# Semaphore waits in the GpSimd constant-setup sequence of a recommendation-model kernel

A Trainium2 kernel in raw Bass, reviewed for correctness before it was run.

## The reference

~~~python
import numpy as np
import jax
import jax.numpy as jnp
def _softmax(x, axis=-1):
    return jax.nn.softmax(x, axis=axis)
def _gelu(x):
    return jax.nn.gelu(x, approximate=True)
def _silu(x):
    return jax.nn.silu(x)
def _sigmoid(x):
    return jax.nn.sigmoid(x)
def _layernorm(x, axis=-1, eps=1e-05):
    m = jnp.mean(x, axis=axis, keepdims=True)
    v = jnp.var(x, axis=axis, keepdims=True)
    return (x - m) / jnp.sqrt(v + eps)
def _scatter_add(tgt, idx, src, axis=0):
    return tgt.at[idx].add(src)
def _segment_sum(src, seg, n):
    return jax.ops.segment_sum(src, seg, n)
kernel_name = 'mk_rec_standalone_d1_rec_r8_9b014a'
def setup_inputs(seed: int=0):
    np.random.seed(seed)
    _w = jnp.asarray
    def _rec_inputs():
        import jax
        import jax.numpy as jnp
        _rk = jax.random.key(seed)
        r_dense_x = -0.00142785 + 1.00275 * jax.random.normal(jax.random.fold_in(_rk, 1), (2048, 13), jnp.float32)
        r_indices = jax.random.randint(jax.random.fold_in(_rk, 2), (26, 2048, 20), 0, 12500, jnp.int32)
        return (r_dense_x, r_indices)
    r_dense_x, r_indices = _rec_inputs()
    def _L0_rec_setup():
        import jax, jax.numpy as jnp
        import numpy as np
        T_TABLES, N_ROWS, M_SPA = (26, 12500, 64)
        BATCH, L_POOL = (512, 20)
        LN_BOT = [13, 512, 256, 64]
        LN_TOP = [415, 512, 256, 1]
        def _mlp_params(key, ln):
            ws, bs = ([], [])
            for i, (n, m) in enumerate(zip(ln[:-1], ln[1:])):
                kw, kb = jax.random.split(jax.random.fold_in(key, i))
                ws.append((jax.random.normal(kw, (m, n), dtype=jnp.float32) * np.sqrt(2.0 / (m + n))).astype(jnp.float32))
                bs.append((jax.random.normal(kb, (m,), dtype=jnp.float32) * np.sqrt(1.0 / m)).astype(jnp.float32))
            return (ws, bs)
        def _mlp(x, params, sigmoid_last):
            n = len(params)
            for i, (w, b) in enumerate(params):
                x = x @ w.T + b
                x = jax.nn.sigmoid(x) if sigmoid_last and i == n - 1 else jax.nn.relu(x)
            return x
        def _forward(dense_x, tables, indices, bot, top):
            x = _mlp(dense_x, bot, sigmoid_last=False)
            pooled = jax.vmap(lambda tab, ix: jnp.take(tab, ix, axis=0).sum(axis=1))(tables, indices)
            Tcat = jnp.concatenate([x[:, None, :], jnp.transpose(pooled, (1, 0, 2))], axis=1)
            Z = jnp.einsum('bim,bjm->bij', Tcat, Tcat)
            ni = T_TABLES + 1
            li, lj = jnp.tril_indices(ni, k=-1)
            R = jnp.concatenate([x, Z[:, li, lj]], axis=1)
            return _mlp(R, top, sigmoid_last=True)
        key = jax.random.key(seed)
        k_x, k_i, k_t, k_bot, k_top = jax.random.split(key, 5)
        inp = {}
        inp['dense_x'] = jax.random.normal(k_x, (BATCH, LN_BOT[0]), dtype=jnp.float32)
        inp['indices'] = jax.random.randint(k_i, (T_TABLES, BATCH, L_POOL), 0, N_ROWS, dtype=jnp.int64)
        bound = np.sqrt(1.0 / N_ROWS)
        inp['tables'] = jax.random.uniform(k_t, (T_TABLES, N_ROWS, M_SPA), dtype=jnp.float32, minval=-bound, maxval=bound)
        wb, bb = _mlp_params(k_bot, LN_BOT)
        wt, bt = _mlp_params(k_top, LN_TOP)
        for i in range(3):
            inp[f'w_bot{i}'], inp[f'b_bot{i}'] = (wb[i], bb[i])
            inp[f'w_top{i}'], inp[f'b_top{i}'] = (wt[i], bt[i])
        return inp
    _L0_rec_all = _L0_rec_setup()
    _L0_rec_in = {k: v for k, v in _L0_rec_all.items() if k in ('tables', 'w_bot0', 'b_bot0', 'w_bot1', 'b_bot1', 'w_bot2', 'b_bot2', 'w_top0', 'b_top0', 'w_top1', 'b_top1', 'w_top2', 'b_top2')}
    del _L0_rec_all
    return {'r_dense_x': r_dense_x, 'r_indices': r_indices, 'L0_rec_tables': _L0_rec_in['tables'], 'L0_rec_w_bot0': _L0_rec_in['w_bot0'], 'L0_rec_b_bot0': _L0_rec_in['b_bot0'], 'L0_rec_w_bot1': _L0_rec_in['w_bot1'], 'L0_rec_b_bot1': _L0_rec_in['b_bot1'], 'L0_rec_w_bot2': _L0_rec_in['w_bot2'], 'L0_rec_b_bot2': _L0_rec_in['b_bot2'], 'L0_rec_w_top0': _L0_rec_in['w_top0'], 'L0_rec_b_top0': _L0_rec_in['b_top0'], 'L0_rec_w_top1': _L0_rec_in['w_top1'], 'L0_rec_b_top1': _L0_rec_in['b_top1'], 'L0_rec_w_top2': _L0_rec_in['w_top2'], 'L0_rec_b_top2': _L0_rec_in['b_top2']}
def reference(r_dense_x, r_indices, L0_rec_tables, L0_rec_w_bot0, L0_rec_b_bot0, L0_rec_w_bot1, L0_rec_b_bot1, L0_rec_w_bot2, L0_rec_b_bot2, L0_rec_w_top0, L0_rec_b_top0, L0_rec_w_top1, L0_rec_b_top1, L0_rec_w_top2, L0_rec_b_top2):
    import jax
    import jax.numpy as jnp
    def _L0_rec_ref(dense_x, indices, tables, w_bot0, b_bot0, w_bot1, b_bot1, w_bot2, b_bot2, w_top0, b_top0, w_top1, b_top1, w_top2, b_top2):
        import jax, jax.numpy as jnp
        import numpy as np
        T_TABLES, N_ROWS, M_SPA = (26, 12500, 64)
        BATCH, L_POOL = (512, 20)
        LN_BOT = [13, 512, 256, 64]
        LN_TOP = [415, 512, 256, 1]
        def _mlp_params(key, ln):
            ws, bs = ([], [])
            for i, (n, m) in enumerate(zip(ln[:-1], ln[1:])):
                kw, kb = jax.random.split(jax.random.fold_in(key, i))
                ws.append((jax.random.normal(kw, (m, n), dtype=jnp.float32) * np.sqrt(2.0 / (m + n))).astype(jnp.float32))
                bs.append((jax.random.normal(kb, (m,), dtype=jnp.float32) * np.sqrt(1.0 / m)).astype(jnp.float32))
            return (ws, bs)
        def _mlp(x, params, sigmoid_last):
            n = len(params)
            for i, (w, b) in enumerate(params):
                x = x @ w.T + b
                x = jax.nn.sigmoid(x) if sigmoid_last and i == n - 1 else jax.nn.relu(x)
            return x
        def _forward(dense_x, tables, indices, bot, top):
            x = _mlp(dense_x, bot, sigmoid_last=False)
            pooled = jax.vmap(lambda tab, ix: jnp.take(tab, ix, axis=0).sum(axis=1))(tables, indices)
            Tcat = jnp.concatenate([x[:, None, :], jnp.transpose(pooled, (1, 0, 2))], axis=1)
            Z = jnp.einsum('bim,bjm->bij', Tcat, Tcat)
            ni = T_TABLES + 1
            li, lj = jnp.tril_indices(ni, k=-1)
            R = jnp.concatenate([x, Z[:, li, lj]], axis=1)
            return _mlp(R, top, sigmoid_last=True)
        bot = [(w_bot0, b_bot0), (w_bot1, b_bot1), (w_bot2, b_bot2)]
        top = [(w_top0, b_top0), (w_top1, b_top1), (w_top2, b_top2)]
        return _forward(dense_x, tables, indices, bot, top)
    y = _L0_rec_ref(r_dense_x, r_indices, L0_rec_tables, L0_rec_w_bot0, L0_rec_b_bot0, L0_rec_w_bot1, L0_rec_b_bot1, L0_rec_w_bot2, L0_rec_b_bot2, L0_rec_w_top0, L0_rec_b_top0, L0_rec_w_top1, L0_rec_b_top1, L0_rec_w_top2, L0_rec_b_top2)
    return y
_drawn_inputs = setup_inputs
def setup_inputs(seed=0):
    import zlib
    import numpy as np
    out = dict(_drawn_inputs(seed))
    spreads = {}
    factors = {'r_dense_x': 8.0,
     'L0_rec_tables': 8.0,
     'L0_rec_w_bot0': 8.0,
     'L0_rec_b_bot0': 8.0,
     'L0_rec_w_bot1': 8.0,
     'L0_rec_b_bot1': 8.0,
     'L0_rec_w_bot2': 8.0,
     'L0_rec_b_bot2': 6.787,
     'L0_rec_w_top0': 4.116,
     'L0_rec_b_top0': 54.224,
     'L0_rec_w_top1': 5.197,
     'L0_rec_b_top1': 200.0}
    for name, (base, spread) in spreads.items():
        noise = np.random.default_rng([zlib.crc32(name.encode()), seed]).standard_normal(out[name].shape)
        drawn = base * np.exp(spread * noise) if base else spread * noise
        out[name] = jnp.asarray(drawn.astype(out[name].dtype))
    for name, factor in factors.items():
        out[name] = (out[name] * factor).astype(out[name].dtype)
    return out
~~~

## The kernel before

This version failed with a data race:

~~~text
RaceCondition: Serialization hazard (Pool instruction with Q7 core 4 writing SBUF partitions 64-79 then Pool instruction with Q7 core 0 writing SBUF partitions 64-79): the earlier instruction is Pool instruction #5 and engine Pool is only synchronized with Pool instructions through #4 when the current instruction issues; two Q7 cores both reading, or both writing, the same 16 SBUF partitions at the same time can corrupt data and hang the Pool engine (seen on trn2 hardware). Make the Pool engine wait for the earlier instruction's completion before it issues the current one.
Earlier instruction:
I-481 :  PL Memset out=[dt.float32@ident_set:[[128, 128], [1, 128]]] mode=Const constant=0  update:S[const_step]++1
Current instruction:
I-483 :  PL Iota out=[dt.float32@iota_p_set+64:[[1, 64], [1, 1]]] pattern=[[0, 1]] base=0 channel_multiplier=1  update:S[const_step]++1
~~~

Parts that the change does not touch are left out, as marked.

~~~python
from contextlib import ExitStack
import concourse.bass as bass
from concourse import mybir
ALU = mybir.AluOpType
ACT = mybir.ActivationFunctionType
AX = mybir.AxisListType
F32 = mybir.dt.float32
F16 = mybir.dt.float16
BF16 = mybir.dt.bfloat16
I32 = mybir.dt.int32
U32 = mybir.dt.uint32
I16 = mybir.dt.int16
F8 = mybir.dt.float8e3
P = 128
QUAD = 32
BANK = 512
ROUND = 1.5 * 2.0 ** 23
HI_EXP = 14
LO_SHIFT = 11
COUNT_UNIT = 2.0 ** 6
EXP_UNIT = 2 ** 23
EXP_MASK = 0x7F800000
TINY = 2.0 ** -100
def build(nc, dense_x, indices, tables, w_bot, b_bot, w_top, b_top, out):
    T, B, L = indices.shape
    _, ROWS, D = tables.shape
    SLOTS = T + 1
    TG = 5
    TP = T - TG
    SPAN = -(-ROWS // P)
    COLS = -(-SPAN // 3)
    ABSENT = SPAN * P
    HALVES = 2
    HS = P // HALVES // L
    HK = HS * L
    HP = P // HALVES
    HC = HS * COLS
    GS = HALVES * HS
    GK = GS * L
    NB = BANK
    BLOCKS = B // NB
    GROUPS = -(-NB // GS)
    TAIL = NB - (GROUPS - 1) * GS
    UG = 4
    LG = 2
    SUBS = UG // LG
    UNITS = -(-GROUPS // UG)
    PAIRS = UNITS // 2
    BPAD = GROUPS * GS
    CHUNKS = 7
    CJ = SPAN // CHUNKS
    HALF = (CHUNKS + 1) // 2
# ... lines 53 to 55 left out
    BAG = P
    BAGS = B // BAG
    GB = 4
    PL = 5
    PIECES = L // PL
    assert PIECES * PL == L
    GPAIRS = -(-GB // 2)
    assert TG * BAGS == (TP - 1) * GB
    NBOT = [dense_x.shape[1]] + [w.shape[0] for w in w_bot]
    NTOP = [w_top[0].shape[1]] + [w.shape[0] for w in w_top]
    NF = NTOP[0]
    FCH = -(-NF // P)
    CHUNK_B = B // NB
    PAIR_ROW = [D + i * (i - 1) // 2 for i in range(SLOTS)]
    assert NF == PAIR_ROW[-1] + SLOTS - 1 and NTOP[3] == 1 and NBOT[3] == D
    rows_flat = tables.rearrange("t n d -> (t n) d")
    pooled_dram = nc.dram_tensor("pooled", [(TP + 1) * BLOCKS, D, NB], F32, kind="Internal").ap()
    gathered_dram = nc.dram_tensor("gathered", [GB + TG * BAGS, D, BAG], F32, kind="Internal").ap()
# ... lines 74 to 76 left out
    with ctx:
        def sem(name):
            return ctx.enter_context(nc.semaphore(name))
        weights_in = sem("weights_in")
        consts_ready = sem("consts_ready")
        const_step = sem("const_step")
        turned = sem("turned")
        unturned = sem("unturned")
# ... lines 85 to 139 left out
        def sb(stack, name, shape, dt):
            return stack.enter_context(nc.sbuf_tensor(name, shape, dt))
# ... lines 142 to 179 left out
        NI = BLOCKS * GROUPS
        idx_t = sb(loop, "idx_t", [P, NI], F32)
        scratch = sb(loop, "scratch", [P, NI], F32)
        NIP = NI + UNITS * UG - GROUPS
# ... lines 184 to 198 left out
        HG = 64
        TILES = NB // (2 * HG)
        TB = CHUNK_B * 2 * HG
# ... lines 202 to 205 left out
        ALIGN = 16
# ... lines 207 to 218 left out
        ps = ctx.enter_context(nc.psum_tensor("ps", [P, 8, BANK], F32))
# ... lines 220 to 263 left out
                    terms = []
                    for k in range(-(-K // P)):
                        kk = min(P, K - k * P)
                        terms.append((wT(k, kk, m, mm), src(k, kk, n)))
                    yield m, mm, n, terms
        bot_layers = [
            list(layer(NBOT[0], NBOT[1], lambda k, kk, m, mm: w_bot0T[:, m * P:m * P + mm],
                       lambda k, kk, n: xT[:, n * NB:(n + 1) * NB])),
            list(layer(NBOT[1], NBOT[2], lambda k, kk, m, mm: w_bot1T[:, k, m * P:m * P + mm],
                       lambda k, kk, n: h_bot0[:, n % 2, k, :])),
            list(layer(NBOT[2], NBOT[3], lambda k, kk, m, mm: w_bot2T[:, k, :],
                       lambda k, kk, n: h_bot1[:, n % 2, k, :])),
        ]
        top_layers = [
            list(layer(NF, NTOP[1], lambda k, kk, m, mm: w_top0T[0:kk, k, m * P:m * P + mm],
                       lambda k, kk, n: feats[0:kk, k, n * NB:(n + 1) * NB])),
            list(layer(NTOP[1], NTOP[2], lambda k, kk, m, mm: w_top1T[:, k, m * P:m * P + mm],
                       lambda k, kk, n: h_top0[:, n % 2, k, :])),
            list(layer(NTOP[2], 1, lambda k, kk, m, mm: w_top2T[:, k:k + 1],
                       lambda k, kk, n: h_top1[:, n % 2, k, :])),
        ]
        bot_tiles, top_tiles = (sorted(((l, *t) for l, tiles in enumerate(layers) for t in tiles),
                                       key=lambda t: t[3]) for layers in (bot_layers, top_layers))
        LEAD = len(bot_tiles) - UNITS
        assert LEAD >= 0
        TOP_STEPS = len(top_tiles) // TILES
        def needed(tiles, i):
            l, n = tiles[i][0], tiles[i][3]
            done = [j for j, t in enumerate(tiles) if t[0] == l - 1 and t[3] == n]
            return done[-1] + 1 if done else 0
        def pieces(i):
            at, j = PAIR_ROW[i], 0
            while j < i:
                n = min(i - j, P - (at + j) % P)
                yield j, n, (at + j) // P, (at + j) % P
                j += n
        products_dram = nc.dram_tensor("products", [TILES, SLOTS, SLOTS, CHUNK_B, BAG], F32, kind="Internal").ap()
        NPIECE = sum(1 for i in range(1, SLOTS) for _ in pieces(i))
        GRAMS = 8
        NGRAM = NB // GRAMS
        GW = CHUNK_B * (SLOTS - 1)
        GRAMS_PER_TILE = NGRAM // TILES
        PER_UNIT = 4
        def take_diagonals(eng, copy, b, quarters, done):
            r, half, w = b // GRAMS_PER_TILE, b % 2, b % GRAMS_PER_TILE // 2
            g0 = r * 2 * HG + half * HG + GRAMS * w
            eng.wait_ge(grams_ready, b + 1)
            src = ps[:, 2 * (b % 3):2 * (b % 3) + 2, :].rearrange("p a (x c) -> p (a x) c", c=P)
            for k in quarters:
                rows = slice(QUAD * k, QUAD * (k + 1))
                last = copy(zt[rows, 1:, g0:g0 + GRAMS].rearrange("p s x -> p x s"),
                            src[rows, :, k * (SLOTS - 1):(k + 1) * (SLOTS - 1)])
            last.then_inc(done, 1)
        def turn(pe, items, full, out):
            for i, (src, dst) in enumerate(items):
                if i >= 4 * 4 and i % 4 == 0:
                    pe.wait_ge(out, i // 4 - 3)
                kp, m = src.shape[0], src.shape[1]
                last = nc.tensor.transpose(banks[i // 4 % 4][0:m, i % 4 * P:i % 4 * P + kp], src,
                                           ident[0:kp, 0:kp])
                if i % 4 == 3 or i == len(items) - 1:
                    last.then_inc(full, 1)
            pe.wait_ge(out, -(-len(items) // 4))
        def unturn(dve, items, full, out):
            for i, (src, dst) in enumerate(items):
                if i % 4 == 0:
                    dve.wait_ge(full, i // 4 + 1)
                kp, m = src.shape[0], src.shape[1]
                last = nc.vector.tensor_copy(dst, banks[i // 4 % 4][0:m, i % 4 * P:i % 4 * P + kp])
                if i % 4 == 3 or i == len(items) - 1:
                    last.then_inc(out, 1)
        @block.sync
        def _(sp):
            def load_table(src, h):
                j = slice(0, HALF * CJ) if h == 0 else slice(HALF * CJ, SPAN)
                sp.dma_start(raw[:, j, :], src.rearrange("(p j) d -> p j d", p=P)[:, j, :]
                             ).then_inc(table_loaded[h], 16)
            def load_indices(t):
                flat = indices[t].rearrange("b l -> (b l)").rearrange("(k r) -> k r", k=BLOCKS)
                cut = (GROUPS - 1) * GK
                for h in range(HALVES):
                    sp.dma_start(idx_raw[0:GROUPS - 1, :, h * HP:h * HP + HK],
                                 flat[:, 0:cut].rearrange("k (g h r) -> h g k r", h=HALVES, r=HK)[h]
                                 ).then_inc(idx_loaded, 16)
                sp.dma_start(idx_raw[GROUPS - 1:GROUPS, :, 0:TAIL * L],
                             flat[:, cut:NB * L].rearrange("k (g r) -> g k r", g=1)).then_inc(idx_loaded, 16)
            def load_lookups(n):
                flat = indices.rearrange("t b l -> (t b) l")
                sp.dma_start(look_in[:, :, :], flat[bass.ds(n * (GB * BAG) + TP * B, GB * BAG), :].rearrange(
                    "(c p) l -> p c l", p=BAG)).then_inc(look_loaded, 16)
            def store_pooled(t, k):
                sp.wait_ge(pooled_ready, BLOCKS * t + k + 1)
                sp.dma_start(pooled_dram[BLOCKS * t + BLOCKS + k], pooled[:, :]).then_inc(pooled_stored, 16)
                sp.wait_ge(pooled_stored, 16 * (BLOCKS * t + k + 1))
                sp.sem_inc(pooled_free, 1)
            def store_bags(n):
                sp.wait_ge(bags_copied, n + 1)
                for h in range(2):
                    c = (GB - h + 1) // 2
                    dst = gathered_dram[bass.ds(n * GB + h, c, step=2), :, :]
                    sp.dma_start(dst.rearrange("c d b -> d c b"), bags_t[h * D:(h + 1) * D, 0:c, :]
                                 ).then_inc(bags_stored, 16)
                sp.wait_ge(bags_stored, 32 * n + 32)
                sp.sem_inc(bags_free, 1)
            sp.sem_inc(bags_free, 1)
            sp.sem_inc(pooled_free, 1)
            sp.wait_ge(const_step, 4)
            load_indices(0)
            with nc.allow_non_contiguous_dma(reason="small weights and biases"):
                for dst, src in weight_loads:
                    sp.dma_start(dst, src).then_inc(weights_in, 16)
                for h in range(2):
                    load_table(rows_flat[0:SPAN * P, :], h)
                for dst, src in small_top_loads:
                    sp.dma_start(dst, src).then_inc(top_in, 16)
            load_lookups(0)
            sp.wait_ge(idx_turned, 1)
            load_indices(1)
            def beside_table(t, last=False):
                sp.wait_ge(look_ready, GB * t + GB)
                load_lookups(0 if last else t + 1)
                sp.wait_ge(parts_ready, CHUNKS * t + CHUNKS)
                load_table(rows_flat[bass.ds((t + 1) * ROWS, SPAN * P), :], 0)
                load_table(rows_flat[bass.ds((t + 1) * ROWS, SPAN * P), :], 1)
                store_bags(t)
                store_pooled(t, 0)
                if not last:
                    sp.wait_ge(idx_turned, t + 2)
                    load_indices(t + 2)
                store_pooled(t, 1)
                store_pooled(t, 2)
                store_pooled(t, 3)
            with sp.Fori(0, TP - 2) as t:
                beside_table(t)
            beside_table(TP - 2, last=True)
            sp.wait_ge(parts_ready, CHUNKS * TP)
            sp.dma_start(w_top0r[:, :, :], w_top[0].rearrange("(m p) k -> p m k", p=P)).then_inc(top_in, 16)
            sp.dma_start(w_top1r[:, :, :], w_top[1].rearrange("(m p) k -> p m k", p=P)).then_inc(top_in, 16)
            store_pooled(TP - 1, 0)
            store_pooled(TP - 1, 1)
            store_bags(TP - 1)
            def load_slots(r, blocks, s0, s1):
                for half in range(2):
                    g0 = r * 2 * HG + half * HG
                    for k in blocks:
                        sp.dma_start(slots[r % 2][half * D:(half + 1) * D, k, s0:s1, :],
                                     pooled_dram.rearrange("(s k) d g -> k d s g", k=BLOCKS)[
                                         k, :, s0:s1, g0:g0 + HG]).then_inc(slots_in[r % 2], 16)
            def load_gathered(r):
                for half in range(2):
                    for k in range(CHUNK_B):
                        sp.dma_start(slots[r % 2][half * D:(half + 1) * D, k, TP + 1:SLOTS, :],
                                     gathered_dram[GB:, :, :].rearrange(
                                         "(s k r) d g -> k r d s g", k=BLOCKS, s=TG)[
                                         k, r, :, :, half * HG:(half + 1) * HG]).then_inc(slots_in[r % 2], 16)
            def move_pairs(r):
                cols = slice(r * BAG, (r + 1) * BAG)
                sp.wait_ge(diag_act, GRAMS_PER_TILE * (r + 1))
                sp.wait_ge(diag_dve, GRAMS_PER_TILE * (r + 1))
                for k in range(CHUNK_B):
                    sp.dma_start(products_dram[r].rearrange("i j k g -> k j i g")[k, :, 1:, :],
                                 zt[QUAD * k:QUAD * k + SLOTS, 1:, cols]).then_inc(products_stored, 16)
                sp.wait_ge(products_stored, 16 * CHUNK_B * (r + 1))
                for i in range(1, SLOTS):
                    for j, n, ch, p0 in pieces(i):
                        sp.dma_start(feats[p0:p0 + n, ch, r * TB:(r + 1) * TB],
                                     products_dram[r, i, j:j + n, :, :].rearrange("j k g -> j (k g)")
                                     ).then_inc(pairs_in[r], 16)
            sp.wait_ge(block_summed, BLOCKS * TP - 1)
            load_slots(0, range(BLOCKS - 2), 0, TP + 1)
            store_pooled(TP - 1, BLOCKS - 2)
            load_slots(0, [BLOCKS - 2], 0, TP + 1)
            load_slots(0, [BLOCKS - 1], 0, TP)
            load_gathered(0)
            store_pooled(TP - 1, BLOCKS - 1)
            load_slots(0, [BLOCKS - 1], TP, TP + 1)
            load_slots(1, range(BLOCKS), 0, TP + 1)
            load_gathered(1)
            for r in range(TILES):
                sp.dma_start(feats[0:D, 0, r * TB:(r + 1) * TB].rearrange("d (k g) -> d k g", k=BLOCKS),
                             pooled_dram[0:BLOCKS, :, r * BAG:(r + 1) * BAG].rearrange("k d g -> d k g")
                             ).then_inc(dense_in, 16)
            for r in range(TILES):
                if r + 2 < TILES:
                    sp.wait_ge(grams_ready, GRAMS_PER_TILE * (r + 1))
                    load_slots(r + 2, range(BLOCKS), 0, TP + 1)
                    load_gathered(r + 2)
                move_pairs(r)
            for r in range(TILES):
                sp.wait_ge(top_act, TOP_STEPS * (r + 1))
                sp.dma_start(out.rearrange("(k r g) a -> r a k g", k=BLOCKS, r=TILES)[r],
                             y[:, r * TB:(r + 1) * TB].rearrange("a (k g) -> a k g", k=BLOCKS)).then_inc(out_stored, 16)
            sp.wait_ge(out_stored, 16 * TILES)
        @block.gpsimd
        def _(pool):
            def await_alone(semaphore, value):
                pool.wait_ge(semaphore, value)
                pool.sem_inc(pool_waited, 1)
            nc.gpsimd.memset(ident[:, :], 0.0).then_inc(const_step, 1)
            for h in range(HALVES):
                nc.gpsimd.iota(iota_p[h * HP:(h + 1) * HP, :], pattern=[[0, 1]], base=0, channel_multiplier=1,
                               allow_small_or_imprecise_dtypes=True).then_inc(const_step, 1)
            nc.gpsimd.memset(idx_f, float(ABSENT)).then_inc(const_step, 1)
            pool.wait_ge(const_step, 4)
            nc.gpsimd.affine_select(out=ident[:, :], in_=ident[:, :], compare_op=ALU.not_equal, fill=1.0,
                                    base=0, pattern=[[-1, P]], channel_multiplier=1).then_inc(consts_ready, 1)
            nc.gpsimd.iota(iota_by_unit[:, :, :], pattern=[[1, P], [0, LG]], base=0, channel_multiplier=0,
                           allow_small_or_imprecise_dtypes=True).then_inc(const_step, 1)
            nc.gpsimd.iota(iota_s[:, :, :], pattern=[[1, HS], [0, LG]], base=0, channel_multiplier=0,
                           allow_small_or_imprecise_dtypes=True).then_inc(const_step, 1)
            nc.gpsimd.iota(row_base[:, :], pattern=[[ROWS, TG + 1], [0, BAGS]], base=TP * ROWS,
                           channel_multiplier=0, allow_small_or_imprecise_dtypes=True).then_inc(const_step, 1)
            nc.gpsimd.memset(bags_out[:, :, :], 0.0).then_inc(bags_zeroed, 1)
            nc.gpsimd.memset(place_next[:, :, :], 0.0).then_inc(const_step, 1)
            nc.gpsimd.tensor_scalar(iota_p[:, :], iota_p[:, :], -(L - 1) / 2, 1.0 / L,
                                    ALU.add, ALU.mult).then_inc(const_step, 1)
            pool.wait_ge(const_step, 10)
            nc.gpsimd.tensor_scalar(sample_base[:, :], iota_p[:, :], ROUND, -ROUND,
                                    ALU.add, ALU.add).then_inc(const_step, 1)
            pool.wait_ge(const_step, 9)
            nc.gpsimd.tensor_scalar(sample_mask[:, :, :], iota_s[:, :, :], sample_base[:, :], None,
                                    ALU.is_equal).then_inc(consts_ready, 1)
            def table_max(t):
                await_alone(rowmax_ready, t + 1)
                nc.gpsimd.partition_all_reduce(rowmax[:, CHUNKS + 1:CHUNKS + 2], rowmax[:, CHUNKS:CHUNKS + 1], P,
                                               bass.bass_isa.ReduceOp.max).then_inc(tabmax_ready, 1)
            def gather_piece(n, c, s):
                if s == 0:
                    await_alone(look_ready, GB * n + c + 1)
                await_alone(piece_free, PIECES * (GB * n + c) + s + 1)
                for l in range(PL):
                    nc.gpsimd.indirect_dma_start(
                        rows[:, s, l, :], None, rows_flat,
                        bass.IndirectOffsetOnAxis(ap=look[:, c, s * PL + l:s * PL + l + 1].bitcast(U32), axis=0),
                        compute_op=ALU.bypass).then_inc(gathered[s], 16)
            table_max(0)
            with pool.Fori(0, TP - 1) as t:
                for c in range(GB):
                    for s in range(PIECES):
                        gather_piece(t, c, s)
                        if (c, s) == (2, 2):
                            table_max(t + 1)
            pool.wait_ge(block_summed, BLOCKS * TP - 1)
            for q in range(2):
                nc.gpsimd.memset(slots[q][:, :, SLOTS:QUAD, :], 0.0).then_inc(pads_zeroed, 1)
        @block.tensor
        def _(pe):
            def mlp(tiles, into, mm_sem, act_sem, start=0, end=None):
                for i, (l, m, mm, n, terms) in list(enumerate(tiles))[start:end]:
                    ready = max(needed(tiles, i), i + 1 - len(into))
                    if ready > 0:
                        pe.wait_ge(act_sem, ready)
                    for k, (w, x) in enumerate(terms):
                        last = nc.tensor.matmul(into[i % len(into)][0:mm, :], w, x, start=(k == 0),
                                                stop=(k == len(terms) - 1))
                    last.then_inc(mm_sem, 1)
            def turn_indices(t, first=False):
                pe.wait_ge(idx_converted, 3 * t + 3)
                if not first:
                    pe.wait_ge(idx_copied, t)
                for k in range(BLOCKS):
                    last = nc.tensor.transpose(idx_ps[:, k * GROUPS:(k + 1) * GROUPS], idx_f[:, k, :],
                                               ident[0:GROUPS, 0:GROUPS])
                last.then_inc(idx_turned, 1)
            def turn_bags(n, done):
                pe.wait_ge(piece_free, PIECES + PIECES * done)
                for q in range(GPAIRS):
                    last = nc.tensor.transpose(bags_ps[:, q * P:(q + 1) * P],
                                               bags_out[:, 2 * q:2 * q + 2, :].rearrange("p c d -> p (c d)"),
                                               ident[:, :])
                last.then_inc(bags_turned, 1)
            def count_unit(t, k, u, first=False):
                n = UNITS * (BLOCKS * t + k) + u
                if u % 2 == 0:
                    pe.wait_ge(onehots_ready, PAIRS * (BLOCKS * t + k) + u // 2 + 1)
                if not (first and u < 2):
                    pe.wait_ge(counts_ready, n - 1)
                r = (PAIRS * k + u // 2) % 2
                for g in units_of(u):
                    x = g % UG
                    sub, lane = u % 2 * SUBS + x // LG, x % LG
                    for h in range(HALVES):
                        rows_h = slice(h * HP, h * HP + HK)
                        last = nc.tensor.matmul(unit_ps[u % 2][:, h, x * HC:(x + 1) * HC],
                                                onehot_p[rows_h, r, sub, :, lane],
                                                onehot_c[rows_h, r, sub, :, :, lane].rearrange("p c s -> p (c s)"),
                                                start=True, stop=True)
                        if g == units_of(u)[-1]:
                            last.then_inc(unit_counted, 1)
            def await_rows(t, k, j0, j1):
                n = BLOCKS * t + k
                if j0 == 0:
                    pe.wait_ge(counts_ready, UNITS * n + UNITS)
                    pe.wait_ge(acc_free, n + 1)
                for j in range(j0, j1):
                    if k == 0 and j % CJ == 0:
                        pe.wait_ge(parts_ready, CHUNKS * t + j // CJ + 1)
            def sum_rows(t, k, j):
                mm = nc.tensor.matmul(acc[k % 2][:, 0:NB], parts[:, j, :],
                                      count_bytes[k % 2][:, j % COLS, 0:NB, j // COLS],
                                      start=(j == 0), stop=(j == SPAN - 1))
                if j == SPAN - 1:
                    mm.then_inc(block_summed, 1)
                elif k == BLOCKS - 1 and j % CJ == CJ - 1:
                    mm.then_inc(chunk_used, 1)
            def phase(t, k, tn, kn, bags=False):
                for u in range(UNITS):
                    if bags and u == 6:
                        turn_bags(t, GB * t)
                    j1 = SPAN if u == UNITS - 1 else PER_UNIT * (u + 1)
                    await_rows(t, k, PER_UNIT * u, j1)
                    count_unit(tn, kn, u)
                    for j in range(PER_UNIT * u, PER_UNIT * (u + 1)):
                        sum_rows(t, k, j)
                for j in range(PER_UNIT * UNITS, SPAN):
                    sum_rows(t, k, j)
            pe.wait_ge(consts_ready, 1)
            turn_indices(0, first=True)
            pe.wait_ge(weights_in, 16 * len(weight_loads))
            turn(pe, turns, turned, unturned)
            for i in range(len(bot_tiles)):
                mlp(bot_tiles, bot_banks, bot_mm, bot_act, i, i + 1)
                if i >= LEAD:
                    count_unit(0, 0, i - LEAD, first=True)
            pe.wait_ge(bot_act, len(bot_tiles))
            pe.wait_ge(bags_zeroed, 1)
            with pe.Fori(0, TP - 1) as t:
                phase(t, 0, t, 1, bags=True)
                turn_indices(t + 1)
                phase(t, 1, t, 2)
                phase(t, 2, t, 3)
                phase(t, 3, t + 1, 0)
            for k in range(BLOCKS - 1):
                phase(TP - 1, k, TP - 1, k + 1, bags=k == 0)
            await_rows(TP - 1, BLOCKS - 1, 0, SPAN)
            for j in range(SPAN):
                sum_rows(TP - 1, BLOCKS - 1, j)
            pe.wait_ge(counts_ready, UNITS * BLOCKS * TP)
            pe.wait_ge(top_in, 16 * (len(small_top_loads) + 2))
            turn(pe, top_turns, top_turned, top_unturned)
            pe.wait_ge(acc_free, BLOCKS * TP + 2)
            pe.wait_ge(bags_copied, TP)
            pe.wait_ge(pads_zeroed, 2)
            def make_grams(r):
                loads = 2 * 2 * CHUNK_B * (r // 2 + 1) + (2 if r % 2 == 0 else 0)
                pe.wait_ge(slots_in[r % 2], 16 * loads)
                for b in range(r * GRAMS_PER_TILE, (r + 1) * GRAMS_PER_TILE):
                    half, w = b % 2, b % GRAMS_PER_TILE // 2
                    if b >= 3:
                        pe.wait_ge(diag_act, b - 2)
                        pe.wait_ge(diag_dve, b - 2)
                    tile = slots[r % 2][half * D:(half + 1) * D, :, :, :].rearrange("p k s g -> p g k s")
                    for x in range(GRAMS):
                        g = GRAMS * w + x
                        last = nc.tensor.matmul(banks[2 * (b % 3) + x // 4][:, x % 4 * P:x % 4 * P + GW],
                                                tile[:, g, :, :].rearrange("p k s -> p (k s)"),
                                                tile[:, g, :, 1:SLOTS], start=True, stop=True)
                    last.then_inc(grams_ready, 1)
            def top_mlp(r):
                pe.wait_ge(dense_in, 16 * TILES)
                pe.wait_ge(pairs_in[r], 16 * NPIECE)
                mlp(top_tiles, top_banks, top_mm, top_act, TOP_STEPS * r, TOP_STEPS * (r + 1))
            make_grams(0)
            for r in range(1, TILES):
                make_grams(r)
                top_mlp(r - 1)
            top_mlp(TILES - 1)
        @block.scalar
        def _(act):
            def activated(l, m, n, outs, biases):
                cols = slice(n * NB, (n + 1) * NB)
                return (outs[l](m, n, cols) if l < 2 else outs[l][:, cols]), biases[l][:, m:m + 1]
            def make_hi(t, q, first=False):
                c = slice(q * CJ, (q + 1) * CJ)
                if q == 0:
                    act.wait_ge(scale_ready, t + 1)
                if not first and q < CHUNKS - 1:
                    act.wait_ge(chunk_used, (CHUNKS - 1) * (t - 1) + q + 1)
                nc.scalar.activation(parts[:, c, 0:D], raw[:, c, :], ACT.Copy,
                                     scale=coef_next[:, 2:3]).then_inc(hi_ready, 1)
            def make_lo(t, q):
                c = slice(q * CJ, (q + 1) * CJ)
                act.wait_ge(diff_ready, CHUNKS * t + q + 1)
                nc.scalar.activation(parts[:, c, D:2 * D], raw[:, c, :], ACT.Copy,
                                     scale=2.0 ** LO_SHIFT).then_inc(parts_ready, 1)
            def convert_indices(t):
                act.wait_ge(idx_loaded, 48 * t + 48)
                nc.scalar.copy(idx_f[:, :, 0:TAIL * L], idx_raw[:, :, 0:TAIL * L]).then_inc(idx_converted, 1)
                for cols in (slice(TAIL * L, HK), slice(HP, HP + HK)):
                    nc.scalar.copy(idx_f[0:GROUPS - 1, :, cols], idx_raw[0:GROUPS - 1, :, cols]
                                   ).then_inc(idx_converted, 1)
            def copy_bags(n):
                act.wait_ge(bags_turned, n + 1)
                act.wait_ge(bags_free, n + 1)
                nc.scalar.copy(bags_t[:, :, :], bags_ps[:, 0:GPAIRS * BAG].rearrange("p (q b) -> p q b", b=BAG)).then_inc(bags_copied, 1)
            def unpack_unit(t, k, u):
                n = UNITS * (BLOCKS * t + k) + u
                act.wait_ge(unit_counted, HALVES * n + HALVES)
                g = len(units_of(u))
                nc.scalar.copy(
                    counts[k % 2][:, :, u * UG * GS:(u * UG + g) * GS].rearrange(
                        "p c (g h s) -> p h g c s", h=HALVES, s=HS),
                    unit_ps[u % 2][:, :, 0:g * HC].rearrange("p h (g c s) -> p h g c s", c=COLS, s=HS),
                ).then_inc(counts_ready, 1)
# ... lines 668 to 684 left out
            AHEAD = 2
# ... lines 686 to 738 left out
        def _(dve):
# ... lines 740 to 746 left out
            IDX_STEPS = 8
# ... lines 748 to 825 left out
            def onehot_pair(t, k, d, first=False):
                if not (first and d < 2):
                    dve.wait_ge(unit_counted, HALVES * (UNITS * (BLOCKS * t + k) + 2 * d - 2))
                r = (PAIRS * k + d) % 2
                whole = [P, 2 * SUBS, P, LG]
# ... lines 831 to 865 left out
            STEPS = BLOCKS * PAIRS
# ... lines 867 to 896 left out
            AHEAD = 2
# ... lines 898 to 969 left out
_INS = ["r_dense_x", "r_indices", "L0_rec_tables"] + [
    f"L0_rec_{x}_{part}{i}" for part in ("bot", "top") for i in range(3) for x in ("w", "b")]
def kernel(**inputs):
# ... lines 973 to 978 left out
    for name in _INS:
        a = _np.ascontiguousarray(inputs[name])
        arrays[f"in_{name}"] = a
        args[name] = nc.dram_tensor(f"in_{name}", a.shape, _mybir.dt.from_np(a.dtype), kind="ExternalInput").ap()
    B = args["r_dense_x"].shape[0]
    out = nc.dram_tensor("out", (B, 1), _mybir.dt.float32, kind="ExternalOutput").ap()
# ... lines 985 to 991 left out
~~~

## The change

The GpSimd block builds the kernel's constants at start-up: the identity, the partition iotas, the padded index buffer and the sample mask. One iota covers partitions 64-127 and is served there by other Q7 cores than the memsets around it. The change makes the Pool engine wait on `const_step` between the identity memset, the two half iotas and the `idx_f` memset. Two cores then never work on the same 16 partitions at once, and the rest of the kernel stays as it was.

~~~diff
--- before.py
+++ after.py
@@ -460,10 +460,12 @@
                 pool.wait_ge(semaphore, value)
                 pool.sem_inc(pool_waited, 1)
             nc.gpsimd.memset(ident[:, :], 0.0).then_inc(const_step, 1)
             for h in range(HALVES):
+                pool.wait_ge(const_step, h + 1)
                 nc.gpsimd.iota(iota_p[h * HP:(h + 1) * HP, :], pattern=[[0, 1]], base=0, channel_multiplier=1,
                                allow_small_or_imprecise_dtypes=True).then_inc(const_step, 1)
+            pool.wait_ge(const_step, HALVES + 1)
             nc.gpsimd.memset(idx_f, float(ABSENT)).then_inc(const_step, 1)
             pool.wait_ge(const_step, 4)
             nc.gpsimd.affine_select(out=ident[:, :], in_=ident[:, :], compare_op=ALU.not_equal, fill=1.0,
                                     base=0, pattern=[[-1, P]], channel_multiplier=1).then_inc(consts_ready, 1)
~~~

## The check

The check is the build for the chip, then a run in the instruction-level simulator with its race detector on. The run must end, and the outputs must be finite and agree with the reference within bounds. The ways it can end:

A. it passes
B. a data race: two accesses to the same memory (SBUF, PSUM or DRAM) that nothing orders, a PSUM bank conflict among them
C. a semaphore race: a wait that different increments can meet, or an increment or clear that is not ordered with a wait and can change what the wait sees
D. deadlock or hang: instructions wait on each other for ever, whether the build finds the cycle, the simulator stops, or the run times out
E. NaN or inf turns up in an output or on the way
F. wrong values: finite, but they differ from the reference by more than the check allows
G. a read of memory that was never written or still holds another tile's data, or an access out of bounds
H. the build refuses the kernel: no space, an operand or instruction that the hardware rules do not allow, or a check of the builder such as low-precision accumulation
I. the chip stops the program with an error

## The review, before the run

**The reported hazard.** The tool message puts core 4 of the `ident` memset and core 0 of the iota at `iota_p+64` on partitions 64-79. The Trainium skill's GPSIMD page says consecutive Pool instructions are no barrier between the Q7 cores, so a completion wait is the right remedy.

The new waits, counted:
- The `ident` memset raises `const_step` to 1. The h=0 iota waits for 1 and raises it to 2.
- The h=1 iota waits for 2, so the memset has completed. It raises the count to 3.
- `pool.wait_ge(const_step, HALVES + 1)` waits for 3, so the offset iota is done before the `idx_f` memset. That memset covers GROUPS = ceil(512/6) = 86 partitions and so reaches 64-79 again. It raises the count to 4.
- `pool.wait_ge(const_step, 4)` then precedes `affine_select`. Each new wait is met by increments already issued, so none can block.

**Later Pool instructions.** `affine_select`, `iota_by_unit`, `iota_s`, `row_base`, the `bags_out` and `place_next` memsets and the in-place `tensor_scalar` on `iota_p` all appear to start at partition 0. Their core-to-partition mapping is therefore the same. The in-place `tensor_scalar` reads the upper half that the offset iota wrote, and the wait for 4 orders that. No second core hazard shows here.

**Counts for the rest of the setup.** This is the place that deserves the least trust. After 4, the increments of `const_step` in program order are:
- `iota_by_unit`: 5
- `iota_s`: 6
- `row_base`: 7
- `place_next` memset: 8 (the `bags_out` memset goes to `bags_zeroed`, `affine_select` to `consts_ready`)
- `tensor_scalar` on `iota_p`: 9

The next line is `pool.wait_ge(const_step, 10)`. The only visible tenth increment is on the `sample_base` `tensor_scalar`, which stands after that wait in the same in-order Pool stream. Pool therefore waits for an instruction it has not issued.

The following `pool.wait_ge(const_step, 9)` guards `sample_mask`, which reads `sample_base`. The data flow calls for 9 before `sample_base` (scaled `iota_p` ready) and 10 before `sample_mask` (`sample_base` ready). The two thresholds stand the wrong way round.

**Can another engine supply the tenth?** The visible SP, PE and ACT code never increments `const_step`; SP only waits for 4. Parts of ACT and most of DVE are left out. An unordered increment there would make Pool's waits for 1, 2, 3 and 4 ambiguous. Even with such an increment, a wait for 9 after a wait for 10 would order nothing. The visible count fits a Pool-only semaphore with total 10.

**Why the earlier run did not show it.** The race was reported at the second iota, before Pool reached this wait. The change removes that stop and lets Pool go on to it.

**What stalls.** `sample_mask` never issues, so `consts_ready` stops at 1. `table_max(0)` comes later in the Pool stream, so `tabmax_ready` is never raised, and no gather is issued.
- PE passes `consts_ready >= 1` and starts the bottom MLP. LEAD = 28 - 22 = 6, so after tile 6 `count_unit(0, 0, 0)` waits on `onehots_ready`, which presumably needs the mask.
- SP stops in `beside_table(0)` on `look_ready` or `parts_ready`. The latter follows from the table maximum.

No engine can release Pool.

**Other points checked.**
- SP's `sp.wait_ge(const_step, 4)` still means the `idx_f` memset is complete.
- `bags_zeroed` is raised before the blocked wait, so it is no second cause.
- `pe.wait_ge(consts_ready, 1)` follows `affine_select`, as intended.
- Shapes, PSUM banks, numerics and DMA layouts are untouched. Wrong values or NaN would need the run to get past the setup.

Chances: A 6%, B 4%, C 2%, D 84%, E 0.5%, F 1%, G 1%, H 1%, I 0.5%.

Forecast: D.

## The result

The version deadlocked.

~~~text
DeadlockException: Deadlock detected!
simulate(): machine quiescent with 54 timeline(s) still parked — deadlock:
  core 0 I-4583: parked on SemWait { wait: SyncWait { sync_type: semaphore, id: 105, ant_name: Some("bot_mm"), wait_mode: sem_ge_imm, wait_value: Some(1), wait_reg: None }, receive_overhead_ns: 8 }
  core 0 I-4585: parked on DeviceAcquire { device: Engine { engine: Activation, component: WAIT_STAGE }, role: OTHER, parts: DeviceParts { mask: 65535, mode: 0 } }
  core 0 I-4587: parked on DeviceAcquire { device: Engine { engine: Activation, component: WAIT_STAGE }, role: OTHER, parts: DeviceParts { mask: 65535, mode: 0 } }
  core 0 I-4589: parked on DeviceAcquire { device: Engine { engine: Activation, component: WAIT_STAGE }, role: OTHER, parts: DeviceParts { mask: 65535, mode: 0 } }
  core 0 I-4591: parked on DeviceAcquire { device: Engine { engine: Activation, component: WAIT_STAGE }, role: OTHER, parts: DeviceParts { mask: 65535, mode: 0 } }
  core 0 I-4593: parked on DeviceAcquire { device: Engine { engine: Activation, component: WAIT_STAGE }, role: OTHER, parts: DeviceParts { mask: 65535, mode: 0 } }
  core 0 I-4595: parked on DeviceAcquire { device: Engine { engine: Activation, component: WAIT_STAGE }, role: OTHER, parts: DeviceParts { mask: 65535, mode: 0 } }
  core 0 I-4597: parked on DeviceAcquire { device: Engine { engine: Activation, component: WAIT_STAGE }, role: OTHER, parts: DeviceParts { mask: 65535, mode: 0 } }
  core 0 I-4599: parked on DeviceAcquire { device: Engine { engine: Activation, component: WAIT_STAGE }, role: OTHER, parts: DeviceParts { mask: 65535, mode: 0 } }
  core 0 I-4607: parked on DeviceAcquire { device: Engine { engine: Activation, component: ISSUE_QUEUE }, role: OTHER, parts: DeviceParts { mask: 65535, mode: 0 } }
  core 0 I-499: parked on SemWait { wait: SyncWait { sync_type: semaphore, id: 102, ant_name: Some("const_step"), wait_mode: sem_ge_imm, wait_value: Some(10), wait_reg: None }, receive_overhead_ns: 35 }
  core 0 I-501: parked on DeviceAcquire { device: Engine { engine: Pool, component: WAIT_STAGE }, role: OTHER, parts: DeviceParts { mask: 65535, mode: 0 } }
  core 0 I-503: parked on DeviceAcquire { device: Engine { engine: Pool, component: WAIT_STAGE }, role: OTHER, parts: DeviceParts { mask: 65535, mode: 0 } }
  core 0 I-5894: parked on SemWait { wait: SyncWait { sync_type: semaphore, id: 101, ant_name: Some("consts_ready"), wait_mode: sem_ge_imm, wait_value: Some(2), wait_reg: None }, receive_overhead_ns: 11 
~~~

## The repair

A later version passed the same check. Against the failing version:

~~~diff
--- before.py
+++ after.py
@@ -473,22 +473,22 @@
                            allow_small_or_imprecise_dtypes=True).then_inc(const_step, 1)
             nc.gpsimd.iota(iota_s[:, :, :], pattern=[[1, HS], [0, LG]], base=0, channel_multiplier=0,
                            allow_small_or_imprecise_dtypes=True).then_inc(const_step, 1)
             nc.gpsimd.iota(row_base[:, :], pattern=[[ROWS, TG + 1], [0, BAGS]], base=TP * ROWS,
                            channel_multiplier=0, allow_small_or_imprecise_dtypes=True).then_inc(const_step, 1)
             nc.gpsimd.memset(bags_out[:, :, :], 0.0).then_inc(bags_zeroed, 1)
             nc.gpsimd.memset(place_next[:, :, :], 0.0).then_inc(const_step, 1)
             nc.gpsimd.tensor_scalar(iota_p[:, :], iota_p[:, :], -(L - 1) / 2, 1.0 / L,
                                     ALU.add, ALU.mult).then_inc(const_step, 1)
-            pool.wait_ge(const_step, 10)
+            pool.wait_ge(const_step, 9)
             nc.gpsimd.tensor_scalar(sample_base[:, :], iota_p[:, :], ROUND, -ROUND,
                                     ALU.add, ALU.add).then_inc(const_step, 1)
-            pool.wait_ge(const_step, 9)
+            pool.wait_ge(const_step, 10)
             nc.gpsimd.tensor_scalar(sample_mask[:, :, :], iota_s[:, :, :], sample_base[:, :], None,
                                     ALU.is_equal).then_inc(consts_ready, 1)
             def table_max(t):
                 await_alone(rowmax_ready, t + 1)
                 nc.gpsimd.partition_all_reduce(rowmax[:, CHUNKS + 1:CHUNKS + 2], rowmax[:, CHUNKS:CHUNKS + 1], P,
                                                bass.bass_isa.ReduceOp.max).then_inc(tabmax_ready, 1)
             def gather_piece(n, c, s):
                 if s == 0:
                     await_alone(look_ready, GB * n + c + 1)
~~~

## Why

**The fault.** The Pool stream contains a wait that, in the printed code, only the next Pool instruction can satisfy. In code order:

- `pool.wait_ge(const_step, 10)`: the waiter.
- The `sample_base` `tensor_scalar` with `.then_inc(const_step, 1)`: the holder of the missing increment, directly after the waiter.
- `pool.wait_ge(const_step, 9)`
- The `sample_mask` `tensor_scalar`, which raises `consts_ready`.

Pool waits for an increment that its own following instruction makes, and it cannot issue that instruction until the wait ends.

**The arithmetic.** The visible increments of `const_step`, in order:

| Instruction | Value after it |
|---|---|
| `ident` memset | 1 |
| two `iota_p` iotas | 2, 3 |
| `idx_f` memset | 4 |
| `iota_by_unit`, `iota_s`, `row_base` | 5, 6, 7 |
| `place_next` memset | 8 |
| in-place `tensor_scalar` on `iota_p` | 9 |
| `sample_base` `tensor_scalar` | 10 |

`affine_select` raises `consts_ready` and the `bags_out` memset raises `bags_zeroed`, so neither counts. At the wait for 10 the semaphore stands at 9.

**The message.** I-499 is parked on `const_step` with wait value 10, and I-501 and I-503 are parked for Pool's `WAIT_STAGE` behind it. I-5894 is parked on `consts_ready` at 2. `affine_select` supplies 1, and the second increment belongs to `sample_mask`, which stands after the blocked wait. I-5894 is probably on the Vector engine, whose lines are mostly left out; the message does not name its engine. I-4583 waits for `bot_mm` at 1, so no bottom MLP tile had completed. A likely link is `turn(pe, turns, turned, unturned)`, which stands before the MLP loop and ends by waiting on `unturned`.

**Part of the change.** The change did not introduce the two swapped thresholds; they stand in the version before as well. That run ended with the race report at the second iota, before Pool reached the wait for 10. The new waits for 1, 2 and 3 are each met by earlier Pool increments. Pool got through them, and this run reported no race before it went quiescent.

**The repair.** Two lines change, exchanging 9 and 10. With 9 first, `sample_base` issues once the scaling of `iota_p` is complete, and its completion raises the count to 10. With 10 second, `sample_mask` issues once `sample_base` is complete. Each wait now names the producer of what its instruction reads. This is a cure: the impossible wait is gone and both data dependencies are ordered.

The first line removes the deadlock. Changing only the second would leave it in place. Changing only the first would leave `sample_mask` guarded by 9, which says nothing about `sample_base`; whether the detector would object to that is not run. The waits that the change added stay as they are in the version that passed and have nothing to do with this deadlock.

**What is not settled.** The message counts 54 parked timelines and only 14 are printed, so the exact stopping places of PE and SP are not shown. The version before the change, without its race, is not run; by the count it would stop at the same wait.

## On a chip

The fault would hang a chip too: the count never reaches 10, and the Pool instruction that would raise it stands behind the wait in the same instruction stream. The Trainium skill's page on debugging hangs names unsatisfiable semaphore waits as a cause of kernel hangs; the rest follows from the code, and no chip run is shown.

## The review in hindsight

The review named the fault and chose the right letter. The deciding step was to count past the edited lines to the end of the setup: "`tensor_scalar` on `iota_p`: 9", then "The only visible tenth increment is on the `sample_base` `tensor_scalar`, which stands after that wait". It also gave the two thresholds the data flow calls for, which are those of the repair.

One downstream claim does not hold. The review said that PE "starts the bottom MLP" and stops after tile 6 in `count_unit`. The message shows I-4583 still waiting for `bot_mm` at 1, so no bottom tile had completed. The review skipped `turn(pe, turns, turned, unturned)`, which stands between `turn_indices(0, first=True)` and the MLP loop and needs another engine's `unturned` increments. That line was printed, so the claim that PE reached the MLP needed a check first. The helper `unturn` is printed, but its call is left out above. Its statement that SP stops in `beside_table(0)` is neither confirmed nor refuted by the printed part of the message.

## What to carry to other kernels

When a change lets a run get past an earlier failure, recount every later wait on the same semaphore, because the earlier failure may have hidden an older fault. On a semaphore that a single engine raises and also waits on, each threshold that this engine waits for must be reachable from increments that stand before the wait in its own stream. Consecutive waits whose thresholds fall, such as 10 and then 9, deserve a check against what each guarded instruction reads.
